# Raw-Bass GRU scan with a ternary-weight output projection: four-engine pipeline with hand-written semaphores, PSUM bias seeding and rolled loops

A Trainium2 kernel in raw Bass, reviewed for correctness before it was run.

## The reference

~~~python
import numpy as np
import jax
import jax.numpy as jnp
def _softmax(x, axis=-1):
    return jax.nn.softmax(x, axis=axis)
def _gelu(x):
    return jax.nn.gelu(x, approximate=True)
def _silu(x):
    return jax.nn.silu(x)
def _sigmoid(x):
    return jax.nn.sigmoid(x)
def _layernorm(x, axis=-1, eps=1e-05):
    m = jnp.mean(x, axis=axis, keepdims=True)
    v = jnp.var(x, axis=axis, keepdims=True)
    return (x - m) / jnp.sqrt(v + eps)
def _scatter_add(tgt, idx, src, axis=0):
    return tgt.at[idx].add(src)
def _segment_sum(src, seg, n):
    return jax.ops.segment_sum(src, seg, n)
kernel_name = 'mk_adaln_ffn_d1_seqx_r8_dcd929'
def setup_inputs(seed: int=0):
    np.random.seed(seed)
    _w = jnp.asarray
    def _rec_inputs():
        import jax
        import jax.numpy as jnp
        _rk = jax.random.key(seed)
        x = -1.394e-06 + 0.9999 * jax.random.normal(jax.random.fold_in(_rk, 1), (32, 32, 256), jnp.float32)
        _lenS = 32 - jax.random.randint(jax.random.fold_in(_rk, 7), (32,), 0, max(1, 32 // 4) + 1, jnp.int32)
        _lenS2 = 32 - jax.random.randint(jax.random.fold_in(_rk, 8), (32,), 0, max(1, 32 // 4) + 1, jnp.int32)
        cond_2048 = -0.00499425 + 1.0058 * jax.random.normal(jax.random.fold_in(_rk, 11), (32, 256), jnp.float32)
        return (x, cond_2048)
    x, cond_2048 = _rec_inputs()
    def _L0_cond_setup():
        import jax, jax.numpy as jnp
        import numpy as np
        B, T, D = (16, 128, 256)
        key = jax.random.key(seed)
        k0, k1, k2, k3 = jax.random.split(key, 4)
        scale = 1.0 / np.sqrt(D)
        return {'initial_state': jax.random.normal(k0, (B, D), jnp.float32), 'inputs': jax.random.normal(k1, (B, T, D), jnp.float32), 'W_ih': jax.random.normal(k2, (D, 3 * D), jnp.float32) * scale, 'W_hh': jax.random.normal(k3, (D, 3 * D), jnp.float32) * scale, 'b_ih': jnp.zeros((3 * D,), jnp.float32), 'b_hh': jnp.zeros((3 * D,), jnp.float32)}
    _L0_cond_all = _L0_cond_setup()
    _L0_cond_in = {k: v for k, v in _L0_cond_all.items() if k in ('W_ih', 'W_hh', 'b_ih', 'b_hh')}
    del _L0_cond_all
    def _L0_ffn_setup():
        import jax, jax.numpy as jnp
        import numpy as np
        B, S, D_IN, D_OUT = (4, 256, 256, 256)
        EPS = 1e-10
        key = jax.random.key(seed)
        kx, kw, kb = jax.random.split(key, 3)
        x = jax.random.normal(kx, (B, S, D_IN), dtype=jnp.float32)
        weight = jax.random.normal(kw, (D_OUT, D_IN), dtype=jnp.float32) * 0.02
        bias = jax.random.normal(kb, (D_OUT,), dtype=jnp.float32) * 0.02
        return {'x': x, 'weight': weight, 'bias': bias}
    _L0_ffn_all = _L0_ffn_setup()
    _L0_ffn_in = {k: v for k, v in _L0_ffn_all.items() if k in ('weight', 'bias')}
    del _L0_ffn_all
    return {'x': x, 'cond_2048': cond_2048, 'L0_cond_W_ih': _L0_cond_in['W_ih'], 'L0_cond_W_hh': _L0_cond_in['W_hh'], 'L0_cond_b_ih': _L0_cond_in['b_ih'], 'L0_cond_b_hh': _L0_cond_in['b_hh'], 'L0_ffn_weight': _L0_ffn_in['weight'], 'L0_ffn_bias': _L0_ffn_in['bias']}
def reference(x, cond_2048, L0_cond_W_ih, L0_cond_W_hh, L0_cond_b_ih, L0_cond_b_hh, L0_ffn_weight, L0_ffn_bias):
    import jax
    import jax.numpy as jnp
    def _L0_cond_ref(initial_state, inputs, W_ih, W_hh, b_ih, b_hh):
        import jax, jax.numpy as jnp
        import numpy as np
        B, T, D = (16, 128, 256)
        def cell(h, x):
            gi = x @ W_ih + b_ih
            gh = h @ W_hh + b_hh
            i_r, i_z, i_n = jnp.split(gi, 3, axis=-1)
            h_r, h_z, h_n = jnp.split(gh, 3, axis=-1)
            r = jax.nn.sigmoid(i_r + h_r)
            z = jax.nn.sigmoid(i_z + h_z)
            n = jnp.tanh(i_n + r * h_n)
            h_new = (1.0 - z) * n + z * h
            return (h_new, h_new)
        xs = jnp.swapaxes(inputs, 0, 1)
        _, hs = jax.lax.scan(cell, initial_state, xs)
        return jnp.swapaxes(hs, 0, 1)
    def _L0_ffn_ref(x, weight, bias):
        import jax, jax.numpy as jnp
        import numpy as np
        B, S, D_IN, D_OUT = (4, 256, 256, 256)
        EPS = 1e-10
        scale = jnp.mean(jnp.abs(weight))
        w_t = jnp.clip(jnp.round(weight / (scale + EPS)), -1.0, 1.0)
        w_ste = weight + jax.lax.stop_gradient(w_t * scale - weight)
        return jnp.einsum('bsi,oi->bso', x, w_ste) + bias
    x = x + _L0_ffn_ref(_L0_cond_ref(cond_2048, x, L0_cond_W_ih, L0_cond_W_hh, L0_cond_b_ih, L0_cond_b_hh), L0_ffn_weight, L0_ffn_bias)
    return x
_drawn_inputs = setup_inputs
def setup_inputs(seed=0):
    import zlib
    import numpy as np
    out = dict(_drawn_inputs(seed))
    spreads = {'L0_cond_b_ih': (0.0, 0.558), 'L0_cond_b_hh': (0.0, 0.8)}
    factors = {'L0_ffn_bias': 2.782}
    for name, (base, spread) in spreads.items():
        noise = np.random.default_rng([zlib.crc32(name.encode()), seed]).standard_normal(out[name].shape)
        drawn = base * np.exp(spread * noise) if base else spread * noise
        out[name] = jnp.asarray(drawn.astype(out[name].dtype))
    for name, factor in factors.items():
        out[name] = (out[name] * factor).astype(out[name].dtype)
    return out
~~~

## The kernel

A first version; none has passed the check yet.

The kernel runs a 32-step GRU over a batch of 32, then applies a ternarised linear layer with bias and a residual add. The hidden state is packed as four 32-row blocks over 128 partitions, so that 32×32 Vector transposes give the stationary operand and column-tiled matmuls fill all four PSUM quadrants. ScalarE seeds PSUM with the biases and PE accumulates onto them; the input product of the next step and the projection of the previous four-step group fill PE's idle time. SP, ACT, PE and DVE each run a peeled prologue, a rolled loop of two trips of eight steps, and a peeled epilogue, all tied together by cumulative semaphores.

~~~python
from contextlib import ExitStack
import concourse.bass as bass
from concourse import mybir
F32 = mybir.dt.float32
ALU = mybir.AluOpType
ACT = mybir.ActivationFunctionType
AX = mybir.AxisListType
P = 128
B, T, D = 32, 32, 256
BLOCKS = P // B
BW = D // BLOCKS
HALVES = 2
HW = BW // HALVES
GROUP = BLOCKS
GROUPS = T // GROUP
RING = 2 * GROUP
EPS = 1e-10
LOOPS = T // RING - 2
WT_STEPS = 9
def gru_projection_kernel(nc, x, h0, w_ih, w_hh, b_ih, b_hh, w_out, b_out, out):
    x_packed = x.rearrange("b t (j e) -> j b t e", j=BLOCKS)
    x_rows = x.rearrange("b t d -> t b d")
    out_rows = out.rearrange("b t d -> t b d")
    h0_packed = h0.rearrange("b (j e) -> j b e", j=BLOCKS)
    w_ih_rows = w_ih.rearrange("(j c d) n -> c j d n", j=BLOCKS, c=HALVES)
    w_hh_rows = w_hh.rearrange("(j c d) n -> c j d n", j=BLOCKS, c=HALVES)
    w_out_packed = w_out.rearrange("(q o) (j e) -> j o q e", o=B, j=BLOCKS)
    R, Z, N = 0, 1, 2
    def bias_rows(b, gate):
        return b[gate * D:(gate + 1) * D].rearrange("(j a e) -> j a e", j=BLOCKS, a=1).to_broadcast([BLOCKS, B, BW])
    with ExitStack() as ctx:
        def sb(name, shape):
            return ctx.enter_context(nc.sbuf_tensor(name, shape, F32))
        def pb(name, width):
            return ctx.enter_context(nc.psum_tensor(name, [P, 512], F32))[:, 0:width]
        def sem(name):
            return ctx.enter_context(nc.semaphore(name))
        wi = sb("wi", [P, HALVES, 3 * D])
        wh = sb("wh", [P, HALVES, 3 * D])
        wo = sb("wo", [P, D // B, BW])
        wt = sb("wt", [P, D // B, HALVES, B])
        w_pos = sb("w_pos", [P, D // B, HALVES, B])
        w_neg = sb("w_neg", [P, D // B, HALVES, B])
        w_abs = sb("w_abs", [P, D // B, BW])
        x_in = sb("x_in", [P, RING, BW])
        xT = sb("xT", [P, GROUP, HALVES, B])
        x_res = sb("x_res", [P, 2, D])
        y = sb("y", [P, 2, D])
        h = sb("h", [P, BW])
        hT = sb("hT", [P, HALVES, RING, B])
        gate_bias = sb("gate_bias", [P, 4, BW])
        bias_hh = sb("bias_hh", [P, 2, BW])
        out_bias = sb("out_bias", [P, D])
        zeros = sb("zeros", [P, D])
        ones = sb("ones", [P, P])
        r = sb("r", [P, BW])
        z = sb("z", [P, BW])
        u = sb("u", [P, BW])
        n = sb("n", [P, BW])
        rhn = sb("rhn", [P, BW])
        n_pre = sb("n_pre", [P, BW])
        zh = sb("zh", [P, BW])
        un = sb("un", [P, BW])
        abs_sum = sb("abs_sum", [P, 1])
        scale = sb("scale", [P, 1])
        above = sb("above", [P, 1])
        below = sb("below", [P, 1])
        ps_rh = [pb(f"ps_rh{i}", 2 * BW) for i in range(2)]
        ps_zi = [pb(f"ps_zi{i}", 2 * BW) for i in range(2)]
        ps_y = [pb(f"ps_y{i}", D) for i in range(2)]
        ps_sum = pb("ps_sum", 1)
        s_x = sem("s_x")
        s_res = sem("s_res")
        s_wi = sem("s_wi")
        s_wh = sem("s_wh")
        s_wo = sem("s_wo")
        s_h0 = sem("s_h0")
        s_bias = sem("s_bias")
        s_obias = sem("s_obias")
        s_stored = sem("s_stored")
        s_const = sem("s_const")
        s_flags = sem("s_flags")
        s_gbias = sem("s_gbias")
        s_xT = sem("s_xT")
        s_seed = sem("s_seed")
        s_yseed = sem("s_yseed")
        s_rh = sem("s_rh")
        s_zi = sem("s_zi")
        s_r = sem("s_r")
        s_z = sem("s_z")
        s_u = sem("s_u")
        s_n = sem("s_n")
        s_rhn = sem("s_rhn")
        s_npre = sem("s_npre")
        s_zh = sem("s_zh")
        s_un = sem("s_un")
        s_h = sem("s_h")
        s_hT = sem("s_hT")
        s_yp = sem("s_yp")
        s_y = sem("s_y")
        s_wt = sem("s_wt")
        s_abs = sem("s_abs")
        s_sum = sem("s_sum")
        block = ctx.enter_context(nc.Block())
        @block.sync
        def _(sp):
            def load_x(g, slot):
                for j in range(BLOCKS):
                    sp.dma_start(x_in[j * B:(j + 1) * B, slot * GROUP:(slot + 1) * GROUP, :],
                                 x_packed[j, :, bass.ds(g * GROUP, GROUP), :]).then_inc(s_x, 16)
            def load_residual(g, slot):
                sp.dma_start(x_res[:, slot, :], x_rows[bass.ds(g * GROUP, GROUP)]).then_inc(s_res, 16)
            def store(g, slot):
                sp.dma_start(out_rows[bass.ds(g * GROUP, GROUP)], y[:, slot, :]).then_inc(s_stored, 16)
            load_x(0, 0)
            for c in range(HALVES):
                sp.dma_start(wi[:, c, :], w_ih_rows[c]).then_inc(s_wi, 16)
            for c in range(HALVES):
                sp.dma_start(wh[:, c, :], w_hh_rows[c]).then_inc(s_wh, 16)
            for j in range(BLOCKS):
                sp.dma_start(wo[j * B:(j + 1) * B], w_out_packed[j]).then_inc(s_wo, 16)
            load_x(1, 1)
            for g in range(2):
                load_residual(g, g)
                sp.wait_ge(s_xT, (g + 1) * GROUP)
                load_x(g + 2, g)
            def period(g, slot):
                sp.wait_ge(s_y, (g - 2) + 1)
                store(g - 2, slot)
                load_residual(g, slot)
                if g_loads_x:
                    sp.wait_ge(s_xT, (g + 1) * GROUP)
                    load_x(g + 2, slot)
            g_loads_x = True
            with sp.Fori(1, GROUPS // 2 - 1) as i:
                for slot in range(2):
                    period(2 * i + slot, slot)
            g_loads_x = False
            for slot in range(2):
                period(GROUPS - 2 + slot, slot)
            for slot in range(2):
                sp.wait_ge(s_y, GROUPS - 2 + slot + 1)
                store(GROUPS - 2 + slot, slot)
            sp.wait_ge(s_stored, 16 * GROUPS)
        @block.gpsimd
        def _(pool):
            for part, (b, gate) in enumerate([(b_ih, R), (b_hh, N), (b_ih, Z), (b_ih, N)]):
                pool.dma_start(gate_bias[:, part, :], bias_rows(b, gate)).then_inc(s_bias, 16)
            for part, gate in enumerate([R, Z]):
                pool.dma_start(bias_hh[:, part, :], bias_rows(b_hh, gate)).then_inc(s_bias, 16)
            pool.dma_start(out_bias[:, :], b_out.rearrange("(a o) -> a o", a=1).to_broadcast([P, D])).then_inc(s_obias, 16)
        @block.scalar
        def _(act):
            act.dma_start(h[:, :], h0_packed).then_inc(s_h0, 16)
            def seed(s):
                act.activation(ps_zi[s % 2], gate_bias[:, 2:4, :].rearrange("p g e -> p (g e)"), ACT.Copy).then_inc(s_seed, 1)
                act.activation(ps_rh[s % 2], gate_bias[:, 0:2, :].rearrange("p g e -> p (g e)"), ACT.Copy).then_inc(s_seed, 1)
            def seed_y(slot):
                act.activation(ps_y[slot], out_bias[:, :], ACT.Copy).then_inc(s_yseed, 1)
            def step(t, s):
                last = isinstance(t, int) and t == T - 1
                if s % GROUP == 0 and not (isinstance(t, int) and t < GROUP):
                    seed_y((s // GROUP + 1) % 2)
                if not last:
                    seed(s + 1)
                act.wait_ge(s_rh, t + 1)
                for c in range(HALVES):
                    act.activation(r[:, c * HW:(c + 1) * HW], ps_rh[s % 2][:, c * HW:(c + 1) * HW],
                                   ACT.Sigmoid).then_inc(s_r, 1)
                act.wait_ge(s_zi, t + 1)
                act.activation(z[:, :], ps_zi[s % 2][:, 0:BW], ACT.Sigmoid).then_inc(s_z, 1)
                act.activation(u[:, :], ps_zi[s % 2][:, 0:BW], ACT.Sigmoid, scale=-1.0).then_inc(s_u, 1)
                for c in range(HALVES):
                    act.wait_ge(s_npre, HALVES * t + c + 1)
                    act.activation(n[:, c * HW:(c + 1) * HW], n_pre[:, c * HW:(c + 1) * HW],
                                   ACT.Tanh).then_inc(s_n, 1)
            act.wait_ge(s_gbias, 1)
            act.wait_ge(s_flags, 1)
            seed(0)
            act.wait_ge(s_wo, 16 * BLOCKS)
            act.activation(w_abs[:, :, :], wo[:, :, :], ACT.Abs, accum_out=abs_sum[:, :]).then_inc(s_abs, 1)
            act.wait_ge(s_obias, 16)
            for t in range(RING):
                step(t, t)
            with act.Fori(1, LOOPS + 1) as i:
                for k in range(RING):
                    step(RING * i + k, k)
            for t in range(T - RING, T):
                step(t, t % RING)
            seed_y((GROUPS - 1) % 2)
        @block.tensor
        def _(pe):
            def tiles(bank, c0, stationary, moving):
                for j in range(BLOCKS):
                    mov = moving(j)
                    width = mov.shape[1] if len(mov.shape) == 2 else mov.shape[1] * mov.shape[2]
                    done = pe.matmul(bank[j * B:(j + 1) * B, c0:c0 + width], stationary, mov,
                                     start=False, stop=True, tile_position=(0, j * B), skip_group_check=True)
                return done
            def gates(w, c, first, count, stride=1):
                v = w[:, c, :].rearrange("p (g j e) -> p j g e", g=3, j=BLOCKS)
                return lambda j: v[:, j, first:first + stride * (count - 1) + 1:stride, :]
            def inputs_product(t, s):
                pe.wait_ge(s_xT, t + 1)
                pe.wait_ge(s_seed, 2 * (t + 1))
                for c in range(HALVES):
                    tiles(ps_zi[s % 2], 0, xT[:, s % GROUP, c, :], gates(wi, c, Z, 2))
                for c in range(HALVES):
                    tiles(ps_rh[s % 2], 0, xT[:, s % GROUP, c, :], gates(wi, c, R, 1))
            def hidden_product(t, s):
                for c in range(HALVES):
                    pe.wait_ge(s_hT, HALVES * t + c + 1)
                    done = tiles(ps_rh[s % 2], 0, hT[:, c, s % RING, :], gates(wh, c, R, 2, N - R))
                done.then_inc(s_rh, 1)
                for c in range(HALVES):
                    done = tiles(ps_zi[s % 2], 0, hT[:, c, s % RING, :], gates(wh, c, Z, 1))
                done.then_inc(s_zi, 1)
            def project(slot, piece, steps=range(GROUP)):
                c, half = piece % HALVES, piece // HALVES
                width = D // 2
                v = wt[:, :, c, :][:, half * width // B:(half + 1) * width // B, :]
                for q in steps:
                    ring = (slot * GROUP + q + 1) % RING
                    done = pe.matmul(ps_y[slot][q * B:(q + 1) * B, half * width:(half + 1) * width],
                                     hT[:, c, ring, :], v, start=False, stop=True,
                                     tile_position=(0, q * B), skip_group_check=True)
                return done
            def step(t, s, g):
                hidden_product(t, s)
                if not (isinstance(t, int) and t == T - 1):
                    inputs_product(t + 1, s + 1)
                if not (isinstance(t, int) and t < GROUP):
                    piece = s % GROUP
                    if piece == 0:
                        pe.wait_ge(s_yseed, g)
                        if isinstance(t, int) and t == GROUP:
                            pe.wait_ge(s_wt, WT_STEPS)
                    done = project((s // GROUP + 1) % 2, piece)
                    if piece == GROUP - 1:
                        done.then_inc(s_yp, 1)
            pe.wait_ge(s_const, 2)
            for bank in ps_rh + ps_zi + ps_y:
                for j in range(BLOCKS):
                    done = pe.matmul(bank[j * B:(j + 1) * B, :], zeros[:, 0:B], zeros[:, 0:bank.shape[1]],
                                     start=True, stop=True, tile_position=(0, j * B))
            done.then_inc(s_flags, 1)
            pe.wait_ge(s_wi, 16 * HALVES)
            inputs_product(0, 0)
            pe.wait_ge(s_wh, 16 * HALVES)
            for t in range(RING):
                step(t, t, t // GROUP)
                if t == 0:
                    pe.wait_ge(s_abs, 1)
                    pe.matmul(ps_sum, ones[:, :], abs_sum[:, :], start=True, stop=True).then_inc(s_sum, 1)
            with pe.Fori(1, LOOPS + 1) as i:
                for k in range(RING):
                    step(RING * i + k, k, 2 * i + k // GROUP)
            for t in range(T - RING, T):
                step(t, t % RING, t // GROUP)
            pe.wait_ge(s_yseed, GROUPS)
            for c in range(HALVES):
                pe.wait_ge(s_hT, HALVES * T + c + 1)
                for half in range(2):
                    done = project((GROUPS - 1) % 2, 2 * half + c)
            done.then_inc(s_yp, 1)
        @block.vector
        def _(dve):
            def transpose_x(s):
                dve.transpose(xT[:, s % GROUP, :, :].rearrange("p c b -> p (c b)"), x_in[:, s % RING, :]).then_inc(s_xT, 1)
            def read_out(g, slot):
                dve.wait_ge(s_yp, g + 1)
                dve.wait_ge(s_res, 16 * (g + 1))
                if not (isinstance(g, int) and g < 2):
                    dve.wait_ge(s_stored, 16 * (g - 1))
                dve.tensor_tensor(y[:, slot, :], ps_y[slot], x_res[:, slot, :], ALU.add).then_inc(s_y, 1)
            def step(t, s, g):
                last_steps = isinstance(t, int) and t >= T - 2
                if not last_steps:
                    if s % GROUP == GROUP - 2:
                        dve.wait_ge(s_x, 16 * BLOCKS * (g + 2))
                    transpose_x(s + 2)
                if s % GROUP == 0 and not (isinstance(t, int) and t < RING):
                    read_out(g - 2, (s // GROUP) % 2)
                half = [slice(c * HW, (c + 1) * HW) for c in range(HALVES)]
                for c in range(HALVES):
                    dve.wait_ge(s_r, HALVES * t + c + 1)
                    dve.tensor_tensor(rhn[:, half[c]], ps_rh[s % 2][:, BW + c * HW:BW + (c + 1) * HW], r[:, half[c]],
                                      ALU.mult).then_inc(s_rhn, 1)
                for c in range(HALVES):
                    dve.wait_ge(s_rhn, HALVES * t + c + 1)
                    if c == 0:
                        dve.wait_ge(s_zi, t + 1)
                    dve.tensor_tensor(n_pre[:, half[c]], ps_zi[s % 2][:, BW + c * HW:BW + (c + 1) * HW], rhn[:, half[c]],
                                      ALU.add).then_inc(s_npre, 1)
                dve.wait_ge(s_z, t + 1)
                dve.tensor_tensor(zh[:, :], z[:, :], h[:, :], ALU.mult).then_inc(s_zh, 1)
                dve.wait_ge(s_u, t + 1)
                for c in range(HALVES):
                    dve.wait_ge(s_n, HALVES * t + c + 1)
                    dve.tensor_tensor(un[:, half[c]], u[:, half[c]], n[:, half[c]], ALU.mult).then_inc(s_un, 1)
                dve.wait_ge(s_zh, t + 1)
                for c in range(HALVES):
                    dve.wait_ge(s_un, HALVES * t + c + 1)
                    dve.tensor_tensor(h[:, half[c]], un[:, half[c]], zh[:, half[c]], ALU.add).then_inc(s_h, 1)
                for c in range(HALVES):
                    dve.wait_ge(s_h, HALVES * t + c + 1)
                    dve.transpose(hT[:, c, (s + 1) % RING, :], h[:, half[c]]).then_inc(s_hT, 1)
            def prepare_w_out(t):
                flat = lambda a: a.rearrange("p q c o -> p (q c o)")
                if t == 0:
                    dve.wait_ge(s_wo, 16 * BLOCKS)
                    dve.transpose(flat(wt), wo[:, :, :].rearrange("p q e -> p (q e)")).then_inc(s_wt, 1)
                if t == 1:
                    dve.wait_ge(s_sum, 1)
                    dve.tensor_scalar(scale[:, :], ps_sum, 1.0 / (D * D), None, ALU.mult).then_inc(s_wt, 1)
                    dve.wait_ge(s_wt, 2)
                    dve.tensor_scalar(above[:, :], scale[:, :], EPS, 0.5, ALU.add, ALU.mult).then_inc(s_wt, 1)
                    dve.wait_ge(s_wt, 3)
                    dve.tensor_scalar(below[:, :], above[:, :], -1.0, None, ALU.mult).then_inc(s_wt, 1)
                    dve.wait_ge(s_wt, 4)
                    dve.tensor_scalar(flat(w_pos), flat(wt), above[:, :], scale[:, :], ALU.is_gt, ALU.mult).then_inc(s_wt, 1)
                if t == 2:
                    dve.tensor_scalar(flat(w_neg), flat(wt), below[:, :], scale[:, :], ALU.is_lt, ALU.mult).then_inc(s_wt, 1)
                    dve.wait_ge(s_wt, 6)
                    dve.tensor_tensor(flat(w_pos), flat(w_pos), flat(w_neg), ALU.subtract).then_inc(s_wt, 1)
                if t == 3:
                    dve.wait_ge(s_wt, 7)
                    dve.tensor_tensor(flat(w_neg), flat(w_pos), flat(wt), ALU.subtract).then_inc(s_wt, 1)
                    dve.wait_ge(s_wt, 8)
                    dve.tensor_tensor(flat(wt), flat(wt), flat(w_neg), ALU.add).then_inc(s_wt, 1)
            dve.memset(zeros[:, :], 0.0).then_inc(s_const, 1)
            dve.memset(ones[:, :], 1.0).then_inc(s_const, 1)
            dve.wait_ge(s_h0, 16)
            for c in range(HALVES):
                dve.transpose(hT[:, c, 0, :], h[:, c * HW:(c + 1) * HW]).then_inc(s_hT, 1)
            dve.wait_ge(s_x, 16 * BLOCKS)
            for t in range(2):
                transpose_x(t)
            dve.wait_ge(s_bias, 16 * 6)
            dve.tensor_tensor(gate_bias[:, 0:3:2, :], gate_bias[:, 0:3:2, :], bias_hh[:, :, :], ALU.add).then_inc(s_gbias, 1)
            for t in range(RING):
                if t < GROUP:
                    prepare_w_out(t)
                step(t, t, t // GROUP)
            with dve.Fori(1, LOOPS + 1) as i:
                for k in range(RING):
                    step(RING * i + k, k, 2 * i + k // GROUP)
            for t in range(T - RING, T):
                step(t, t % RING, t // GROUP)
            for g in range(GROUPS - 2, GROUPS):
                read_out(g, g % 2)
_INS = ["x", "cond_2048", "L0_cond_W_ih", "L0_cond_W_hh", "L0_cond_b_ih", "L0_cond_b_hh", "L0_ffn_weight", "L0_ffn_bias"]
def kernel(**inputs):
    import concourse.bacc as bacc
    import numpy as np
    from concourse.bass_utils import run_bass_kernel_spmd
    nc = bacc.Bacc("TRN2", target_bir_lowering=False, num_devices=1)
    arrays, args = {}, []
    for name in _INS:
        a = np.ascontiguousarray(inputs[name])
        arrays[f"in_{name}"] = a
        args.append(nc.dram_tensor(f"in_{name}", a.shape, mybir.dt.from_np(a.dtype), kind="ExternalInput").ap())
    y = nc.dram_tensor("out_y", (B, T, D), F32, kind="ExternalOutput").ap()
    gru_projection_kernel(nc, *args, y)
    return run_bass_kernel_spmd(nc, [arrays], core_ids=[0]).results[0]["out_y"]
~~~

## The check

The check is the build for the chip, then a run in the instruction-level simulator with its race detector on. The run must end, and the outputs must be finite and agree with the reference within bounds. The ways it can end:

A. it passes
B. a data race: two accesses to the same memory (SBUF, PSUM or DRAM) that nothing orders, a PSUM bank conflict among them
C. a semaphore race: a wait that different increments can meet, or an increment or clear that is not ordered with a wait and can change what the wait sees
D. deadlock or hang: instructions wait on each other for ever, whether the build finds the cycle, the simulator stops, or the run times out
E. NaN or inf turns up in an output or on the way
F. wrong values: finite, but they differ from the reference by more than the check allows
G. a read of memory that was never written or still holds another tile's data, or an access out of bounds
H. the build refuses the kernel: no space, an operand or instruction that the hardware rules do not allow, or a check of the builder such as low-precision accumulation
I. the chip stops the program with an error

## The review, before the run

**Layout: safe.** `xT`, `hT` and `wt` all carry K as (j, d) for half c, matching `"(j c d) n -> c j d n"`. `gates(wh, c, R, 2, N - R)` slices 0:3:2, so `ps_rh` holds R and hidden N while `ps_zi` holds Z and input N. The bias parts R, N_hh, Z, N_ih match. `project` pieces 0..3 cover two halves of K times two column halves.

**PSUM bits: safe.** Seven banks are used. The zero matmuls with `start=True` set the bits on every column later accumulated, and `s_flags` orders them before `seed(0)`. ScalarE seeds leave the bits set.

**Bank reuse: safe.** `seed(s + 1)` rewrites the bank of step t-1 after ACT has waited for both `s_npre` halves of t-1, so after DVE's reads of it. PE waits `2 * (t + 1)` on `s_seed`. `ps_y` is reseeded three groups later, after `read_out`.

**Rings: safe.** At step 4g+4 DVE overwrites the `hT` slot of index 4g-3. Its chain through `s_r` and `s_rh` puts PE's last projection of that slot first. `xT` and `x_in` reuse is covered by `s_rh` and `s_xT`.

**Totals: balanced.** `s_hT` ends at 66, `s_yseed` at 8, `s_yp` at 8, `s_x` at 512, `s_stored` at 128 and `s_wt` at 9. No cyclic wait was found in the prologue.

**Numerics: safe.** The threshold 0.5·(scale+EPS) reproduces round and clip, and sigmoid(-a) gives 1-z.

**Doubtful 1, least trusted: DMA semaphores shared by transfers in flight.** SP issues `load_x(0, 0)` (four DMAs, 64 on `s_x`), the weights, then `load_x(1, 1)` (another 64 on `s_x`). No wait separates them; SP's first wait is on `s_xT`. DVE then executes `dve.wait_ge(s_x, 16 * BLOCKS)`, which is 64 out of a possible 128.

The Trainium skill's DMA page says one DMA's sixteen increments come from engines that finish independently, and that completion is not FIFO per issuer. Increments from group 1 can therefore fill the count while a piece of group 0 is missing. The page asks for one semaphore per in-flight slot.

The same shape recurs in `s_res`: residuals 0 and 1 can both be outstanding when `read_out(0)` waits for 16. It also recurs in `s_stored`: stores g-2 and g-1 can overlap under the wait for `16 * (g - 1)`. No line closes this. It is harmless only if the detector treats one queue as ordered. By contrast `s_wi`, `s_wh`, `s_wo` and `s_bias` are each awaited in full.

**Doubtful 2: two engines reading one bank.** DVE starts `rhn` half 0 after the first `s_r`, while ACT may still read `ps_rh[s % 2]` for half 1. DVE's `n_pre` and ACT's z and u all start on `s_zi` in one bank. The skill's PSUM page counts ScalarE-read against VectorE-read on one bank and quadrant as a collision. PE writes are kept apart from reads, for example by `dve.wait_ge(s_zi, t + 1)`, but read against read is not. A detector that needs a write would accept it.

**Doubtful 3: a negative wait.** `read_out` is first reached in the loop at i=1, k=0. There g is an expression, so the `isinstance` guard does not skip the wait, and `16 * (g - 1)` is -16. An unsigned comparison would hang DVE at t=8.

**Build risks.** DMAs pair [128, n] with [4, 32, n]. Moving operands are 3-D against 2-D outputs. Both look deliberate.

The `s_x` wait comes earliest in time, before the first step.

A 0.28, B 0.19, C 0.30, D 0.10, E 0.01, F 0.03, G 0.01, H 0.07, I 0.01

Forecast: C

## The result

The version failed with a semaphore race.

~~~text
SemaphoreRace: SP (I-64) increments semaphore 100:s_x from 64 to 80 and is not ordered after DVE (I-1661)'s wait for it >= 64, which can be met by SP (I-52) (incremented it to 16), SP (I-53) (incremented it to 32), SP (I-54) (incremented it to 48), SP (I-55) (incremented it to 64) and also by SP (I-53) (incremented it to 32), SP (I-54) (incremented it to 48), SP (I-55) (incremented it to 64) and this update: on hardware the wait may pass after either.
~~~

## The repair

A later version passed the same check. Against the failing version:

~~~diff
--- before.py
+++ after.py
@@ -58,6 +58,7 @@
         u = sb("u", [P, BW])
         n = sb("n", [P, BW])
         rhn = sb("rhn", [P, BW])
+        n_in = sb("n_in", [P, BW])
         n_pre = sb("n_pre", [P, BW])
         zh = sb("zh", [P, BW])
         un = sb("un", [P, BW])
@@ -69,8 +70,8 @@
         ps_zi = [pb(f"ps_zi{i}", 2 * BW) for i in range(2)]
         ps_y = [pb(f"ps_y{i}", D) for i in range(2)]
         ps_sum = pb("ps_sum", 1)
-        s_x = sem("s_x")
-        s_res = sem("s_res")
+        s_x = [sem(f"s_x{i}") for i in range(2)]
+        s_res = [sem(f"s_res{i}") for i in range(2)]
         s_wi = sem("s_wi")
         s_wh = sem("s_wh")
         s_wo = sem("s_wo")
@@ -86,6 +87,8 @@
         s_yseed = sem("s_yseed")
         s_rh = sem("s_rh")
         s_zi = sem("s_zi")
+        s_gi = sem("s_gi")
+        s_nin = sem("s_nin")
         s_r = sem("s_r")
         s_z = sem("s_z")
         s_u = sem("s_u")
@@ -107,9 +110,9 @@
             def load_x(g, slot):
                 for j in range(BLOCKS):
                     sp.dma_start(x_in[j * B:(j + 1) * B, slot * GROUP:(slot + 1) * GROUP, :],
-                                 x_packed[j, :, bass.ds(g * GROUP, GROUP), :]).then_inc(s_x, 16)
+                                 x_packed[j, :, bass.ds(g * GROUP, GROUP), :]).then_inc(s_x[slot], 16)
             def load_residual(g, slot):
-                sp.dma_start(x_res[:, slot, :], x_rows[bass.ds(g * GROUP, GROUP)]).then_inc(s_res, 16)
+                sp.dma_start(x_res[:, slot, :], x_rows[bass.ds(g * GROUP, GROUP)]).then_inc(s_res[slot], 16)
             def store(g, slot):
                 sp.dma_start(out_rows[bass.ds(g * GROUP, GROUP)], y[:, slot, :]).then_inc(s_stored, 16)
             load_x(0, 0)
@@ -125,12 +128,13 @@
                 sp.wait_ge(s_xT, (g + 1) * GROUP)
                 load_x(g + 2, g)
             def period(g, slot):
-                sp.wait_ge(s_y, (g - 2) + 1)
+                sp.wait_ge(s_y, g - 1)
                 store(g - 2, slot)
-                load_residual(g, slot)
                 if g_loads_x:
                     sp.wait_ge(s_xT, (g + 1) * GROUP)
                     load_x(g + 2, slot)
+                sp.wait_ge(s_stored, 16 * (g - 1))
+                load_residual(g, slot)
             g_loads_x = True
             with sp.Fori(1, GROUPS // 2 - 1) as i:
                 for slot in range(2):
@@ -162,11 +166,11 @@
                 if s % GROUP == 0 and not (isinstance(t, int) and t < GROUP):
                     seed_y((s // GROUP + 1) % 2)
                 if not last:
+                    if not (isinstance(t, int) and t == 0):
+                        act.wait_ge(s_u, t)
                     seed(s + 1)
                 act.wait_ge(s_rh, t + 1)
-                for c in range(HALVES):
-                    act.activation(r[:, c * HW:(c + 1) * HW], ps_rh[s % 2][:, c * HW:(c + 1) * HW],
-                                   ACT.Sigmoid).then_inc(s_r, 1)
+                act.activation(r[:, :], ps_rh[s % 2][:, 0:BW], ACT.Sigmoid).then_inc(s_r, 1)
                 act.wait_ge(s_zi, t + 1)
                 act.activation(z[:, :], ps_zi[s % 2][:, 0:BW], ACT.Sigmoid).then_inc(s_z, 1)
                 act.activation(u[:, :], ps_zi[s % 2][:, 0:BW], ACT.Sigmoid, scale=-1.0).then_inc(s_u, 1)
@@ -204,7 +208,8 @@
                 pe.wait_ge(s_xT, t + 1)
                 pe.wait_ge(s_seed, 2 * (t + 1))
                 for c in range(HALVES):
-                    tiles(ps_zi[s % 2], 0, xT[:, s % GROUP, c, :], gates(wi, c, Z, 2))
+                    done = tiles(ps_zi[s % 2], 0, xT[:, s % GROUP, c, :], gates(wi, c, Z, 2))
+                done.then_inc(s_gi, 1)
                 for c in range(HALVES):
                     tiles(ps_rh[s % 2], 0, xT[:, s % GROUP, c, :], gates(wi, c, R, 1))
             def hidden_product(t, s):
@@ -212,6 +217,7 @@
                     pe.wait_ge(s_hT, HALVES * t + c + 1)
                     done = tiles(ps_rh[s % 2], 0, hT[:, c, s % RING, :], gates(wh, c, R, 2, N - R))
                 done.then_inc(s_rh, 1)
+                pe.wait_ge(s_nin, t + 1)
                 for c in range(HALVES):
                     done = tiles(ps_zi[s % 2], 0, hT[:, c, s % RING, :], gates(wh, c, Z, 1))
                 done.then_inc(s_zi, 1)
@@ -267,31 +273,32 @@
         def _(dve):
             def transpose_x(s):
                 dve.transpose(xT[:, s % GROUP, :, :].rearrange("p c b -> p (c b)"), x_in[:, s % RING, :]).then_inc(s_xT, 1)
-            def read_out(g, slot):
+            def read_out(g, rounds, slot):
                 dve.wait_ge(s_yp, g + 1)
-                dve.wait_ge(s_res, 16 * (g + 1))
-                if not (isinstance(g, int) and g < 2):
-                    dve.wait_ge(s_stored, 16 * (g - 1))
+                dve.wait_ge(s_res[slot], 16 * (rounds + 1))
                 dve.tensor_tensor(y[:, slot, :], ps_y[slot], x_res[:, slot, :], ALU.add).then_inc(s_y, 1)
-            def step(t, s, g):
+            def step(t, s, rounds):
+                g = 2 * rounds + s // GROUP
                 last_steps = isinstance(t, int) and t >= T - 2
                 if not last_steps:
                     if s % GROUP == GROUP - 2:
-                        dve.wait_ge(s_x, 16 * BLOCKS * (g + 2))
+                        ahead = s // GROUP + 1
+                        dve.wait_ge(s_x[ahead % 2], 16 * BLOCKS * (rounds + ahead // 2 + 1))
                     transpose_x(s + 2)
                 if s % GROUP == 0 and not (isinstance(t, int) and t < RING):
-                    read_out(g - 2, (s // GROUP) % 2)
+                    read_out(g - 2, rounds - 1, s // GROUP)
+                dve.wait_ge(s_gi, t + 1)
+                dve.tensor_copy(n_in[:, :], ps_zi[s % 2][:, BW:2 * BW]).then_inc(s_nin, 1)
                 half = [slice(c * HW, (c + 1) * HW) for c in range(HALVES)]
-                for c in range(HALVES):
-                    dve.wait_ge(s_r, HALVES * t + c + 1)
+                dve.wait_ge(s_r, t + 1)
+                for c in range(HALVES):
                     dve.tensor_tensor(rhn[:, half[c]], ps_rh[s % 2][:, BW + c * HW:BW + (c + 1) * HW], r[:, half[c]],
                                       ALU.mult).then_inc(s_rhn, 1)
                 for c in range(HALVES):
                     dve.wait_ge(s_rhn, HALVES * t + c + 1)
                     if c == 0:
-                        dve.wait_ge(s_zi, t + 1)
-                    dve.tensor_tensor(n_pre[:, half[c]], ps_zi[s % 2][:, BW + c * HW:BW + (c + 1) * HW], rhn[:, half[c]],
-                                      ALU.add).then_inc(s_npre, 1)
+                        dve.wait_ge(s_nin, t + 1)
+                    dve.tensor_tensor(n_pre[:, half[c]], n_in[:, half[c]], rhn[:, half[c]], ALU.add).then_inc(s_npre, 1)
                 dve.wait_ge(s_z, t + 1)
                 dve.tensor_tensor(zh[:, :], z[:, :], h[:, :], ALU.mult).then_inc(s_zh, 1)
                 dve.wait_ge(s_u, t + 1)
@@ -333,7 +340,7 @@
             dve.wait_ge(s_h0, 16)
             for c in range(HALVES):
                 dve.transpose(hT[:, c, 0, :], h[:, c * HW:(c + 1) * HW]).then_inc(s_hT, 1)
-            dve.wait_ge(s_x, 16 * BLOCKS)
+            dve.wait_ge(s_x[0], 16 * BLOCKS)
             for t in range(2):
                 transpose_x(t)
             dve.wait_ge(s_bias, 16 * 6)
@@ -341,14 +348,14 @@
             for t in range(RING):
                 if t < GROUP:
                     prepare_w_out(t)
-                step(t, t, t // GROUP)
+                step(t, t, 0)
             with dve.Fori(1, LOOPS + 1) as i:
                 for k in range(RING):
-                    step(RING * i + k, k, 2 * i + k // GROUP)
+                    step(RING * i + k, k, i)
             for t in range(T - RING, T):
-                step(t, t % RING, t // GROUP)
+                step(t, t % RING, t // RING)
             for g in range(GROUPS - 2, GROUPS):
-                read_out(g, g % 2)
+                read_out(g, g // 2, g % 2)
 _INS = ["x", "cond_2048", "L0_cond_W_ih", "L0_cond_W_hh", "L0_cond_b_ih", "L0_cond_b_hh", "L0_ffn_weight", "L0_ffn_bias"]
 def kernel(**inputs):
     import concourse.bacc as bacc
~~~

## Which parts matter

Each of these was run through the same check:

- only the part of the repair at lines 128 to 169 (from `sp.wait_ge(s_y, (g - 2) + 1)`) of the failing version: failed with a semaphore race, as before
- the repair without its part at lines 128 to 169 (from `sp.wait_ge(s_y, (g - 2) + 1)`) of the failing version: failed with a data race ("PsumBankConflict: PSUM bank conflict (core 0): DVE READ(ps_rh0) and the earlier Activation READ(ps_rh0) both use PSUM bank 0, partitions 0-31, and nothing orders them: the earlier instruction is Activation instruction #8 and engine DVE is only synchronized with Activation instructions through #7. Two engines may not access one 2048-byte PSUM bank within the same 32-partition quadrant at the same time, reads included and whether or not their bytes overlap (here partitions 0-127 on Activation and 0-127 on DVE): the bank is one single-ported RAM per partiti")
- the repair without its part at lines 207 to 215 (from `tiles(ps_zi[s % 2], 0, xT[:, s % GROUP, c, :], gates(wi, c, Z, 2))`) of the failing version: deadlocked ("DeadlockException: Deadlock detected! / simulate(): machine quiescent with 55 timeline(s) still parked — deadlock: /   core 0 I-1675: parked on SemWait { wait: SyncWait { sync_type: semaphore, id: 119, ant_name: Some("s_gi"), wait_mode: sem_ge_imm, wait_value: Some(1), wait_reg: None }, receive_overhead_ns: 7 }")

## Why

The fault is one semaphore, `s_x`, that counts two groups of DMAs in flight together. SP runs `load_x(0, 0)`, which issues four DMAs, each with `.then_inc(s_x, 16)`. It then issues two DMAs for `wi`, two for `wh` and four for `wo`, and after them `load_x(1, 1)`, four more DMAs on `s_x`. No SP wait stands between the two groups.

DVE meanwhile executes `dve.wait_ge(s_x, 16 * BLOCKS)`, which is 64, before `transpose_x(0)` reads all 128 partitions of `x_in`. The numbers in the message agree with this order. I-52 to I-55 are group 0, twelve instructions lead from I-52 to I-64, and I-64 is the first DMA of group 1.

The tool gives two ways to reach 64. One is I-52 to I-55. The other is I-53, I-54, I-55 and I-64, in which I-52 has not completed and partitions 0 to 31 of `x_in` may not be loaded. Nothing orders I-64 after the wait.

The same shape returns at later waits. At t=2 DVE waits for `16 * BLOCKS * (g + 2)`, or 128. By then `s_xT` can have reached 4, so `load_x(2, 0)` may already be adding to `s_x`. No message shown concerns that wait.

The cure is the split `s_x = [sem(f"s_x{i}") for i in range(2)]` with `.then_inc(s_x[slot], 16)` and the matching DVE waits. After group 0, the next increment of `s_x[0]` comes from `load_x(2, 0)`. SP issues it only after `s_xT` reaches 4, so after `transpose_x(0)`, which follows DVE's wait for 64. Each wait therefore asks for the full total of all that can be outstanding. This orders the events and does not merely silence the check.

The runs agree. The part at lines 128 to 169 alone still fails with a semaphore race. Everything except that part, the split included, gets past it. The split by itself was not run.

The other changes serve other hazards:

- **`s_res` and `s_stored`.** By reading, both have the same defect. `s_res` is split by slot. `sp.wait_ge(s_stored, 16 * (g - 1))` makes SP finish one store before it issues the next inside `period`. It also places the residual load after the store, so `read_out` needs no wait on `s_stored`. No run reported a race on either.
- **The single `r` activation.** Without lines 128 to 169 the check reports a PSUM bank conflict between DVE and Activation reads of `ps_rh0`. In that run `s_r` still rises once per half, and DVE's first wait is for 1. The failing version waits for 1 at t=0 as well, so this second fault was already in it.
- **`n_in`, `s_gi`, `s_nin`.** These keep DVE out of `ps_zi` while ACT reads it. In the run without lines 207 to 215, DVE's step 0 comes to `dve.wait_ge(s_gi, t + 1)` ahead of its copy, while PE's `inputs_product(0, 0)` runs with no `done.then_inc(s_gi, 1)`. DVE waits for an increment that no engine issues. That deadlock comes from removing the producer and shows nothing about the first failure.

`sp.wait_ge(s_y, g - 1)` is the old value rewritten. The evidence does not settle whether `act.wait_ge(s_u, t)` is needed, or whether the old wait with value -16 would have hung.

## On a chip

It could do harm: the Trainium skill's DMA page ("DMA: Bandwidth & Descriptors") says the engines of a DMA finish independently, and reports stale partitions on trn2 when two DMAs in flight shared one semaphore. Here DVE would transpose rows of `x_in` that had not landed. Eight weight DMAs sit between the two groups, so some engine would have to be still on group 0 while others had reached group 1; nothing shown says how often that happens.

## The review in hindsight

The forecast was right. The deciding step was to notice that "SP's first wait is on `s_xT`" and to set DVE's 64 against "a possible 128". That is the arithmetic of the message, and the review also named this wait as the earliest.

The real flaw is in Doubtful 2. The review cited the rule that reads against reads collide, named `rhn` half 0 against ACT's second half, and then softened it with "A detector that needs a write would accept it". The run without lines 128 to 169 shows that this checker counts reads. At t=0 DVE waits for `s_r` to reach 1 while ACT may still have the second half of the same bank to read, so by the rule the review cited the code held a second fault behind the first.

With two such faults found, 0.28 for a pass was too generous. The doubt about the negative wait remains open: the passing version no longer contains that wait.

## What to carry to other kernels

For each wait on a DMA semaphore, add up every increment that nothing orders after that wait. If the sum exceeds the awaited value, later transfers in flight together with an earlier one can stand in for it. Give each buffer slot its own semaphore, and make the next load of that slot wait for the consumer's last read of it, which follows the consumer's wait. In kernels where ScalarE and VectorE share a PSUM bank, order reads against reads too, and be wary of increments per half that let the second engine in early.
